# A change to a kernel

A Trainium2 kernel in raw Bass. Each change is traced through the code before it is run; then its result is given, and at the end why.

## The inputs

From the reference program:

~~~python
kernel_name = 'mk_decoder_preln_d1_seqx_r4_8e77e9'
~~~

The reference program's inputs, by name, type and shape:

~~~text
x: float32 [32, 128, 512]
ctx_1024: float32 [32, 128, 256]
fside_BxSx2_0: float32 [32, 128, 2]
L0_attn_Wq: float32 [512, 512]
L0_attn_Wk: float32 [512, 512]
L0_attn_Wv: float32 [512, 512]
L0_attn_Wo: float32 [512, 512]
L0_xattn_Wq: float32 [512, 512]
L0_xattn_Wkv: float32 [256, 1024]
L0_xattn_Wout: float32 [512, 512]
L0_xattn_bout: float32 [512]
L0_ffn_wq_gate: int32 [1408, 512]
L0_ffn_s_gate: float32 [1408]
L0_ffn_wq_up: int32 [1408, 512]
L0_ffn_s_up: float32 [1408]
L0_ffn_wq_down: int32 [512, 1408]
L0_ffn_s_down: float32 [512]
~~~

## The kernel

This version passes the check below. Parts that the changes do not touch are left out, as marked.

~~~python
import math
from contextlib import ExitStack, contextmanager
import numpy as np
import concourse.bass as bass
from concourse import mybir
P = 128
B = 32
D = 512
KT = D // P
CD = 256
CKT = CD // P
H1, DK1 = 16, 32
H2, DK2 = 32, 16
HID = 1408
HT = HID // P
G = 4
TPB = 4
NBLK = B // TPB
EPS = 1e-5
ZERO_POINT = 128.0
NEG = -1.0e30
THETA = 10000.0
HALF = 4
MAGIC = 12582912.0
TWO_PI = 2.0 * math.pi
PI_A = 6.28125
PI_B = float(np.float32(np.round((TWO_PI - PI_A) * 2.0 ** 20) / 2.0 ** 20))
PI_C = float(np.float32(TWO_PI - PI_A - PI_B))
NCONST = 2 * DK1 + 2
# ... lines 30 to 42 left out
def build_decoder(nc, x, ctx_in, pos, consts, wq1, wk1, wv1, wo1, wq2, wkv2, wo2, bout,
                  wg, sg, wu, su, wd, sd, out, x2_dram):
    fp32, fp32r, i32 = mybir.dt.float32, mybir.dt.float32r, mybir.dt.int32
    ALU = mybir.AluOpType
    ACT = mybir.ActivationFunctionType
    AX = mybir.AxisListType.X
    es = ExitStack()
    with es:
        shared_f, shared = two_types(nc, es, "shared", [P, 6, KT * D], fp32, fp32r)
        ident = es.enter_context(nc.sbuf_tensor("ident", [P, P], fp32))
        mhalf = es.enter_context(nc.sbuf_tensor("mhalf", [P, TPB], fp32))
        low_flag = es.enter_context(nc.sbuf_tensor("low_flag", [1, 1], i32))
        ffn = ffn_head_layout(shared_f, shared, i32, wg, wu, wd)
        ffn["low_flag"] = low_flag
        ffn["x2_out"] = es.enter_context(nc.semaphore("x2_stored"))
# ... lines 58 to 61 left out
PIECES = [(kind, j, min(2, HT - j)) for j in range(0, HT, 2) for kind in "gud"]
HEAD = 3
TURNS = B - 5
STEP = HID * D // P // TURNS
WINDOW = HID * D // P - (TURNS - 1) * STEP
EXACT = 1024.0
def piece_source(n, wg, wu, wd):
    kind, j, m = PIECES[n]
    if kind == "d":
        return wd[j * P:(j + m) * P, :].rearrange("(k p) n -> p k n", p=P)
    return {"g": wg, "u": wu}[kind][:, j * P:(j + m) * P].rearrange("(k p) n -> p k n", p=P)
def piece_view(n, flat):
    kind, j, m = PIECES[n]
    return flat.rearrange("p (k n) -> p k n", k=m if kind == "d" else KT)
def two_types(nc, es, name, shape, fp32, fp32r):
    with ExitStack() as first:
        loaded = first.enter_context(nc.sbuf_tensor(f"{name}_loaded", shape, fp32))
    return loaded, es.enter_context(nc.sbuf_tensor(name, shape, fp32r))
def ffn_head_layout(shared_f, shared, i32, wg, wu, wd):
    half = KT * D // 2
    return {
        "xn": shared_f[:, 0, :].rearrange("p (s d) -> p s d", s=TPB),
        "zT_h": shared[:, 1, :].rearrange("p (k t) -> p k t", k=KT),
        "zT_l": shared[:, 2, :].rearrange("p (k t) -> p k t", k=KT),
        "hi": [piece_view(n, shared[:, 3 + n, 0:half]) for n in range(HEAD)],
        "lo": [piece_view(n, shared[:, 3 + n, half:2 * half]) for n in range(HEAD)],
        "raw": [piece_view(n, shared_f[:, 3 + n, half:2 * half].bitcast(i32)) for n in range(HEAD)],
        "source": [piece_source(n, wg, wu, wd) for n in range(HEAD)],
    }
def block_rows(ap, nb):
    first = nb * TPB
    return ap[bass.ds(first, TPB), :, :].rearrange("s p d -> p s d")
def attention_phase(nc, fp32, fp32r, ALU, ACT, AX, x, ctx_in, pos, consts,
                    wq1, wk1, wv1, wo1, wq2, wkv2, wo2, bout, x2_dram, shared_f, shared, ident, mhalf_c, ffn):
    es = ExitStack()
    with es:
        def sb(name, shape, dt=fp32):
            return es.enter_context(nc.sbuf_tensor(name, shape, dt))
        def sem(name):
            return es.enter_context(nc.semaphore(name))
        WSRC = [("q1", wq1, KT, D), ("k1", wk1, KT, D), ("v1", wv1, KT, D), ("kv2", wkv2, CKT, 2 * D),
                ("o1", wo1, KT, D), ("q2", wq2, KT, D), ("o2", wo2, KT, D)]
        WHI = {n: shared[:, 2 * i, :].rearrange("p (k m) -> p k m", k=KT) for i, (n, _, _, _) in enumerate(WSRC[:3])}
        WLO = {n: shared[:, 2 * i + 1, :].rearrange("p (k m) -> p k m", k=KT) for i, (n, _, _, _) in enumerate(WSRC[:3])}
        LOADED = {n: shared_f[:, 2 * i + 1, :].rearrange("p (k m) -> p k m", k=KT) for i, (n, _, _, _) in enumerate(WSRC[:3])}
# ... lines 107 to 123 left out
        rope_buf = sb("rope_buf", [P, 6, D])
        RA = {n: rope_buf[:, j, :] for j, n in enumerate(("q1", "k1", "q2", "k2"))}
        RB = {n: rope_buf[:, 4 + j % 2, :] for j, n in enumerate(("q1", "k1", "q2", "k2"))}
        qT1, kT1 = sb("qT1", [P, KT, P]), sb("kT1", [P, KT, P])
# ... lines 128 to 137 left out
        cn, cn_h, cn_l = sb("cn", [P, KT, P]), sb("cn_h", [P, KT, P], fp32r), sb("cn_l", [P, KT, P], fp32r)
# ... lines 139 to 150 left out
        def whole(name):
            return LOADED[name][:, :, :]
        bank = [es.enter_context(nc.psum_tensor(f"bank{n}", [P, 512], fp32)) for n in range(8)]
        S = bank[0:G]
        PA, PB, PC, TC = bank[4:8]
        FZ = [S[0], S[1], PA, PC]
# ... lines 157 to 170 left out
        NAMES = ("q1", "k1", "q2", "k2")
        pj = {n: sem(f"proj_{n}_done") for n in NAMES + ("v1", "v2", "o1", "o2")}
        ab = {n: sem(f"rope_{n}_products") for n in NAMES}
        rot = {n: sem(f"rope_{n}_ready") for n in NAMES}
        rT_d = {n: sem(f"{n}_transposed") for n in NAMES}
        rT_r = {n: sem(f"{n}T_ready") for n in NAMES}
# ... lines 177 to 188 left out
        cn_r = {n: sem(f"ctxn{n}_ready") for n in (1, 2)}
        cn_hi = {n: sem(f"ctxn{n}_hi_ready") for n in (1, 2)}
        cn_lo = {n: sem(f"ctxn{n}_lo_ready") for n in (1, 2)}
# ... lines 192 to 200 left out
        block = es.enter_context(nc.Block())
        def wait(eng, s, value):
            if not isinstance(value, int) or value > 0:
                eng.wait_ge(s, value)
        def is_first(q):
            return isinstance(q, int) and q == 0
        def kind(u):
            return int(u[0])
        def nth(u, q):
            return q if u == "1" else 2 * q + (u == "2b")
        def head(u, c, i):
            if u == "1":
                return G * i + c
            j, odd = 2 * (u == "2b") + i // 2, i % 2
            return 2 * (G * j + c) + odd
        ORDER = [w[0] for w in WSRC]
        EARLY, LATE = ORDER[:3], ORDER[3:]
# ... lines 218 to 233 left out
        def _(sp):
# ... lines 235 to 242 left out
            def turn(sq, cq, nx, nz, oq):
# ... lines 244 to 247 left out
                if sq is not None:
                    wait(sp, cxT_lo, sq)
                    sp.dma_start(cx[:, :, :], ctx_in[sq, :, :, :]).then_inc(cx_in, 16)
                    wait(sp, x1_r, sq)
                    sp.dma_start(xB[:, :], x[sq, :, :]).then_inc(xb_in, 16)
                if nz is not None:
# ... lines 254 to 258 left out
            def load_ffn_head():
                sp.wait_ge(rng_p, 1)
                sp.dma_start(rng_line[:, :], rng_col[:, :]).then_inc(rng_row, 16)
                sp.wait_ge(pj["v1"], B)
                sp.wait_ge(x2_out, 16 * (B - 3))
                sp.dma_start(ffn["xn"], block_rows(x2_dram, 0)).then_inc(f_xn, 16)
                for n in range(HEAD):
                    sp.dma_start(ffn["raw"][n], ffn["source"][n]).then_inc(f_w[n], 16)
            schedule(turn, sp.Fori, before_last=load_ffn_head)
        @block.gpsimd
        def _(pool):
# ... lines 270 to 281 left out
            pool.affine_select(out=ident_b[:, :], in_=ident_b[:, :], compare_op=ALU.not_equal, fill=1.0,
                               base=0, pattern=[[-1, P]], channel_multiplier=1).then_inc(c_ready, 1)
            def rough_rstd(n, q):
                pool.wait_ge(ve_r[n], q + 1)
                pool.tensor_tensor(r0[n][:, :], ve[n][:, :], mhalf_c[:, 0:1], ALU.pow).then_inc(rs_r[n], 1)
            def rope_sum(n, q):
                wait(pool, ab[n], q + 1)
                pool.tensor_tensor(RA[n][:, :], RA[n][:, :], RB[n][:, :], ALU.add).then_inc(rot[n], 1)
            def spread(n, q, r, tile, h, w):
                wait(pool, ri_d[n], q)
                pool.wait_ge(ri_r[n], q + 1)
                pool.tensor_tensor(tile[:, :, :], r[:, :].unsqueeze(2).to_broadcast([P, h, w]),
                                   one_c[:, :].unsqueeze(2).to_broadcast([P, h, w]), ALU.mult).then_inc(rb_r[n], 1)
            def split_ctx(q):
                pool.wait_ge(cx_in, 16 * (q + 1))
                wait(pool, pj["v2"], q)
                pool.tensor_tensor(cxT_h[:, :, :], cx[:, :, :], one_c[:, :].unsqueeze(2).to_broadcast([P, CKT, P]),
                                   ALU.mult).then_inc(cxT_hi, 1)
                pool.wait_ge(cxT_hi, q + 1)
                pool.tensor_tensor(cxT_l[:, :, :], cx[:, :, :], cxT_h[:, :, :], ALU.subtract).then_inc(cxT_lo, 1)
            def ctx_low(n, q):
                pool.wait_ge(cn_r[n], q + 1)
                pool.tensor_tensor(cn_l[:, :, :], cn[:, :, :], cn_h[:, :, :], ALU.subtract).then_inc(cn_lo[n], 1)
            def turn(sq, cq, nx, nz, oq):
# ... lines 306 to 325 left out
                if cq is not None:
                    pool.wait_ge(x1_r, cq + 1)
                    wait(pool, x2_r, cq)
                    pool.tensor_tensor(x1B[:, :], x1A[:, :], bout_b[:, :], ALU.add).then_inc(x1b_r, 1)
                if sq is not None:
                    ctx_low(1, sq)
                if nx is not None and cq is not None:
                    rope_sum("q1", nx)
                if sq is not None:
                    if cq is not None:
                        rope_sum("k2", sq)
                    rough_rstd(2, sq)
                if nx is not None and sq is not None:
                    rope_sum("k1", nx)
                if cq is not None:
                    spread(2, cq, rinv2, rbc2, H2, DK2)
            rough_rstd(1, 0)
            pool.wait_ge(c_in, 32)
            schedule(turn, pool.Fori)
        @block.tensor
        def _(pe):
            def transpose4(dst, src, k=KT):
                for j in range(k):
                    last = nc.tensor.transpose(dst[:, j * P:(j + 1) * P], src(j), ident[:, :])
                return last
            def project(dst, th, tl, name, k, cols=slice(0, D), lo_ready=None, fresh=False):
                hi, lo = WHI[name], WLO[name]
                if fresh:
                    pe.wait_ge(w_hi, ORDER.index(name) + 1)
                n = 0
                for a, w in ((th, hi), (th, lo), (tl, hi)):
                    if fresh and w is lo:
                        pe.wait_ge(w_lo, ORDER.index(name) + 1)
                    if a is tl and lo_ready is not None:
                        pe.wait_ge(*lo_ready)
                    for j in range(k):
                        last = nc.tensor.matmul(dst[:, :], a[:, j, :], w[:, j, cols],
                                                start=(n == 0), stop=(n == 3 * k - 1))
                        n += 1
                return last
            def scores1():
                for c in range(G):
                    nc.tensor.matmul(S[c][:, :], ident_b[:, :], causal[:, :, :].rearrange("p g k -> p (g k)"),
                                     start=True, stop=False, skip_group_check=True)
                for j in range(KT):
                    for c in range(G):
                        rows = slice(DK1 * c, DK1 * (c + 1))
                        last = nc.tensor.matmul(S[c][:, j * P:(j + 1) * P], qT1[rows, j, :], kT1[rows, j, :],
                                                start=False, stop=True, skip_group_check=True)
                last.then_inc(s_done[1], 1)
            def scores2(u):
                for i in range(2):
                    j = 2 * (u == "2b") + i
                    for g in range(G):
                        rows = slice(2 * DK2 * g, 2 * DK2 * (g + 1))
                        last = nc.tensor.matmul(S[g][:, 2 * P * i:2 * P * (i + 1)], qT2[rows, j, :],
                                                kT2[rows, j, :, :].rearrange("p e t -> p (e t)"),
                                                start=True, stop=True, skip_group_check=True)
                last.then_inc(s_done[2], 1)
            def transpose_prob(u, q):
                for c in range(G):
                    pe.wait_ge(p_r[kind(u)], G * nth(u, q) + c + 1)
                    transpose4(S[c], lambda i, c=c: prob[:, c, i, :]).then_inc(pT_d[kind(u)], 1)
            def collect(u, q):
                pe.wait_ge(pTe_r[kind(u)], 2 * nth(u, q) + 2)
                pe.wait_ge(pTo_r[kind(u)], 2 * nth(u, q) + 2)
            def attend1():
                for j in range(KT):
                    for c in range(G):
                        h = head("1", c, j)
                        last = nc.tensor.matmul(PC[DK1 * c:DK1 * (c + 1), j * P:(j + 1) * P], v1[:, DK1 * h:DK1 * (h + 1)],
                                                probT[:, c, j, :], start=True, stop=True, skip_group_check=True)
                last.then_inc(av_d[1], 1)
            def attend2(u):
                for i in range(2):
                    j = 2 * (u == "2b") + i
                    for odd, v in enumerate((v2e, v2o)):
                        for g in range(G):
                            last = nc.tensor.matmul(PB[2 * DK2 * g:2 * DK2 * (g + 1), j * P:(j + 1) * P],
                                                    v[:, G * j + g, :, :].rearrange("p a d -> p (a d)"), probT[:, g, 2 * i + odd, :],
                                                    start=(j == 0 and odd == 0), stop=(odd == 1), skip_group_check=True)
                last.then_inc(av_d[2], 1)
            def columns(t):
                return lambda j: t[:, j * P:(j + 1) * P]
            def transpose_z1(q):
                pe.wait_ge(z_r[1], q + 1)
                transpose4(PC, columns(z1)).then_inc(zT_d[1], 1)
            def project_q1(nx):
                pe.wait_ge(zT_hi[1], nx + 1)
                project(PA, z1T_h, z1T_l, "q1", KT, lo_ready=(zT_lo[1], nx + 1)).then_inc(pj["q1"], 1)
            def first_projections():
                pe.wait_ge(zT_hi[1], 1)
                project(PA, z1T_h, z1T_l, "q1", KT, lo_ready=(zT_lo[1], 1), fresh=True).then_inc(pj["q1"], 1)
                project(TC, z1T_h, z1T_l, "k1", KT, fresh=True).then_inc(pj["k1"], 1)
                pe.wait_ge(zT_lo[1], 1)
                project(PC, z1T_h, z1T_l, "v1", KT, fresh=True).then_inc(pj["v1"], 1)
                pe.wait_ge(rot["q1"], 1)
                transpose4(PA, columns(RA["q1"])).then_inc(rT_d["q1"], 1)
                pe.wait_ge(rot["k1"], 1)
                transpose4(TC, columns(RA["k1"])).then_inc(rT_d["k1"], 1)
            def turn(sq, cq, nx, nz, oq):
                has_s, has_c, has_n, has_o = sq is not None, cq is not None, nx is not None, oq is not None
# ... lines 428 to 436 left out
                if has_s:
                    pe.wait_ge(rT_r["q1"], sq + 1)
                    pe.wait_ge(rT_r["k1"], sq + 1)
                    scores1()
                if is_first(sq):
                    pe.wait_ge(v1_r, 1)
                    transpose_z1(1)
                    project_q1(nx)
                    pe.wait_ge(cxT_lo, 1)
                    project(PB, cxT_h, cxT_l, "kv2", CKT, slice(0, D), fresh=True).then_inc(pj["k2"], 1)
                if has_o:
                    pe.wait_ge(rb_r[2], oq + 1)
                    if has_c:
                        pe.wait_ge(zT_hi[2], cq + 1)
                        pe.wait_ge(zT_lo[2], cq + 1)
                    transpose4(TC, columns(rbc2[:, :, :].rearrange("p h d -> p (h d)"))).then_inc(ri_d[2], 1)
                    attend2("2b")
                if has_c:
                    pe.wait_ge(zT_hi[2], cq + 1)
                    project(PA, z2T_h, z2T_l, "q2", KT, lo_ready=(zT_lo[2], cq + 1), fresh=is_first(cq)).then_inc(pj["q2"], 1)
                if has_o:
                    pe.wait_ge(cn_r[2], oq + 1)
                    project(PB, cn_h, cn_l, "o2", KT, lo_ready=(cn_lo[2], oq + 1), fresh=is_first(oq)).then_inc(pj["o2"], 1)
                if has_c:
                    if has_o:
                        pe.wait_ge(riT_r[2], oq + 1)
                    project(TC, cxT_h, cxT_l, "kv2", CKT, slice(D, 2 * D)).then_inc(pj["v2"], 1)
                    pe.wait_ge(rot["q2"], cq + 1)
                    transpose4(PA, columns(RA["q2"])).then_inc(rT_d["q2"], 1)
                if has_s:
                    transpose_prob("1", sq)
                    pe.wait_ge(rb_r[1], sq + 1)
                    if has_c:
                        pe.wait_ge(v2_r, cq + 1)
                    transpose4(TC, columns(rbc1[:, :, :].rearrange("p h d -> p (h d)"))).then_inc(ri_d[1], 1)
                if has_s:
                    collect("1", sq)
                if has_c:
                    pe.wait_ge(rT_r["q2"], cq + 1)
                    pe.wait_ge(rT_r["k2"], cq + 1)
                    scores2("2a")
                if has_s:
                    pe.wait_ge(v1_r, sq + 1)
                    if has_n:
                        pe.wait_ge(zT_hi[1], nx + 1)
                        pe.wait_ge(zT_lo[1], nx + 1)
                    attend1()
                if has_n and has_c:
                    project_q1(nx)
                if has_s and has_c:
                    pe.wait_ge(cxT_lo, sq + 1)
                    pe.wait_ge(riT_r[1], sq + 1)
                    project(TC, cxT_h, cxT_l, "kv2", CKT, slice(0, D)).then_inc(pj["k2"], 1)
                if has_s:
                    pe.wait_ge(cn_r[1], sq + 1)
                    project(PC, cn_h, cn_l, "o1", KT, lo_ready=(cn_lo[1], sq + 1), fresh=is_first(sq)).then_inc(pj["o1"], 1)
                if has_c:
                    transpose_prob("2a", cq)
                if has_n:
                    pe.wait_ge(rot["q1"], nx + 1)
                    transpose4(PA, columns(RA["q1"])).then_inc(rT_d["q1"], 1)
                if has_c:
                    collect("2a", cq)
                    scores2("2b")
                    if has_o:
                        pe.wait_ge(x2_r, oq + 1)
                    pe.wait_ge(v2_r, cq + 1)
                    attend2("2a")
                if has_n:
                    pe.wait_ge(rT_r["q1"], nx + 1)
                    project(PA, z1T_h, z1T_l, "k1", KT).then_inc(pj["k1"], 1)
                    if has_s:
                        pe.wait_ge(x1_r, sq + 1)
                    project(PC, z1T_h, z1T_l, "v1", KT).then_inc(pj["v1"], 1)
                if has_s:
                    pe.wait_ge(rot["k2"], sq + 1)
                    if is_first(sq):
                        pe.wait_ge(riT_r[1], 1)
                    transpose4(TC, columns(RA["k2"])).then_inc(rT_d["k2"], 1)
                if has_c:
                    transpose_prob("2b", cq)
                if has_n:
                    pe.wait_ge(rot["k1"], nx + 1)
                    transpose4(PA, columns(RA["k1"])).then_inc(rT_d["k1"], 1)
                if nz is not None:
                    pe.wait_ge(v1_r, nx + 1)
                    transpose_z1(nz)
                if has_s:
                    pe.wait_ge(z_r[2], sq + 1)
                    pe.wait_ge(rT_r["k2"], sq + 1)
                    transpose4(TC, columns(z2)).then_inc(zT_d[2], 1)
            def transpose_ffn_head():
                pe.wait_ge(f_z, 1)
                for k in range(KT):
                    for s in range(TPB):
                        last = nc.tensor.transpose(FZ[k][:, s * P:(s + 1) * P], ffn["xn"][:, s, k * P:(k + 1) * P], ident[:, :])
                    last.then_inc(f_zT, 1)
# ... lines 534 to 537 left out
        def _(act):
            def split_high(names):
                for name in names:
                    act.wait_ge(w_in[name], 16)
                    nc.scalar.activation(WHI[name][:, :, :], whole(name), ACT.Copy).then_inc(w_hi, 1)
            def flat(t):
                return t[:, :, :].rearrange("p k t -> p (k t)")
            def z1T_high(q):
                act.wait_ge(zT_d[1], q + 1)
                nc.scalar.activation(flat(z1T_h), PC[:, :], ACT.Copy).then_inc(zT_hi[1], 1)
            def exponentials(u, q):
                rs = (rsum1, rsum2)[kind(u) - 1]
                if u != "2b":
                    wait(act, ri_r[kind(u)], q)
                for c in range(G):
                    act.wait_ge(nmax_r[kind(u)], G * nth(u, q) + c + 1)
                    for i in range(G):
                        h = head(u, c, i)
                        last = nc.scalar.activation(prob[:, c, i, :], S[c][:, i * P:(i + 1) * P], ACT.Exp,
                                                    bias=nmax[:, c, i:i + 1], accum_out=rs[:, h:h + 1])
                    last.then_inc(p_r[kind(u)], 1)
            def odd_copies(u, q):
                for c in (1, 3):
                    act.wait_ge(pT_d[kind(u)], G * nth(u, q) + c + 1)
                    nc.scalar.activation(probT[:, c, :, :].rearrange("p g t -> p (g t)"), S[c][:, :], ACT.Copy).then_inc(pTo_r[kind(u)], 1)
            def turn(sq, cq, nx, nz, oq):
                has_s, has_c, has_n, has_o = sq is not None, cq is not None, nx is not None, oq is not None
                if not (has_s or has_c or has_n):
                    for k in range(KT):
                        act.wait_ge(f_zT, k + 1)
                        nc.scalar.activation(ffn["zT_h"][:, k, :], FZ[k][:, :], ACT.Copy).then_inc(f_zTh, 1)
                if has_o:
                    act.wait_ge(ri_d[2], oq + 1)
                    nc.scalar.activation(rT2[:, :], TC[:, :], ACT.Copy).then_inc(riT_r[2], 1)
                if has_s:
                    exponentials("1", sq)
                if has_c:
                    act.wait_ge(pj["v2"], cq + 1)
                    v2p = TC[:, :].rearrange("p (g a d) -> p g a d", a=2, d=DK2)
                    nc.scalar.activation(v2e[:, :, 0, :], v2p[:, :, 0, :], ACT.Copy)
                    nc.scalar.activation(v2o[:, :, 1, :], v2p[:, :, 1, :], ACT.Copy).then_inc(v2_r, 1)
                    act.wait_ge(rT_d["q2"], cq + 1)
                    nc.scalar.activation(flat(qT2), PA[:, :], ACT.Copy).then_inc(rT_r["q2"], 1)
                if has_s:
                    odd_copies("1", sq)
                    act.wait_ge(ri_d[1], sq + 1)
                    nc.scalar.activation(rT1[:, :], TC[:, :], ACT.Copy).then_inc(riT_r[1], 1)
                if has_c:
                    exponentials("2a", cq)
                    odd_copies("2a", cq)
                if has_n:
                    act.wait_ge(rT_d["q1"], nx + 1)
                    nc.scalar.activation(flat(qT1), PA[:, :], ACT.Copy).then_inc(rT_r["q1"], 1)
                if is_first(sq):
                    split_high(LATE[2:])
                if has_c:
                    exponentials("2b", cq)
                if has_n:
                    act.wait_ge(pj["v1"], nx + 1)
                    nc.scalar.activation(v1[:, :], PC[:, :], ACT.Copy).then_inc(v1_r, 1)
                if is_first(nx):
                    nc.scalar.activation(tables[:, 1:2], mhalf_c[:, 0:1], ACT.Exp)
                if has_c:
                    odd_copies("2b", cq)
                if nz is not None:
                    z1T_high(nz)
                if has_s:
                    act.wait_ge(zT_d[2], sq + 1)
                    nc.scalar.activation(flat(z2T_h), TC[:, :], ACT.Copy).then_inc(zT_hi[2], 1)
            act.wait_ge(c_ready, 3)
            nc.scalar.activation(tables[:, 0:1], mhalf_c[:, 0:1], ACT.Sin)
            z1T_high(0)
            split_high(EARLY[:1])
            act.wait_ge(tab, 1)
            nc.scalar.activation(ang_s[:, :], ang_s[:, :], ACT.Sin).then_inc(tab_act, 1)
            nc.scalar.activation(ang_c[:, :], ang_c[:, :], ACT.Sin).then_inc(tab_act, 1)
            split_high(EARLY[1:])
            split_high(LATE[:2])
            def split_ffn_head():
                for n in range(HEAD):
                    act.wait_ge(f_w[n], 16)
                    nc.scalar.activation(ffn["hi"][n], ffn["raw"][n], ACT.Copy, bias=-ZERO_POINT).then_inc(f_hi, 1)
            schedule(turn, act.Fori, after_last=split_ffn_head)
        @block.vector
        def _(dve):
            small = {"n": 0, "base": 0}
            def link(ins):
                small["n"] += 1
                ins.then_inc(dstep, 1)
                dve.wait_ge(dstep, small["base"] + small["n"])
            def flat(t):
                return t[:, :, :].rearrange("p k t -> p (k t)")
            def statistics(n, tile, q):
                link(nc.vector.bn_stats(st[n][:, :], tile[:, :]))
                dve.sem_inc(aggr, 1)
                nc.vector.bn_aggr(mv[n][:, :], st[n][:, :]).then_inc(mv_r[n], 1)
                dve.wait_ge(mv_r[n], q + 1)
                nc.vector.tensor_scalar(ve[n][:, :], mv[n][:, 1:2], EPS, None, ALU.add).then_inc(ve_r[n], 1)
            def normalise(n, tile, z, q):
                t = nt[n]
                dve.wait_ge(rs_r[n], q + 1)
                link(nc.vector.scalar_tensor_tensor(out=t[:, 1:2], in0=r0[n][:, :], scalar=ve[n][:, :], in1=r0[n][:, :],
                                                    op0=ALU.mult, op1=ALU.mult))
                link(nc.vector.tensor_scalar(t[:, 2:3], t[:, 1:2], -0.5, 1.5, ALU.mult, ALU.add))
                link(nc.vector.tensor_tensor(t[:, 3:4], t[:, 2:3], r0[n][:, :], ALU.mult))
                wait(dve, zT_d[n], q)
                nc.vector.tensor_scalar(z[:, :], tile[:, :], mv[n][:, 0:1], t[:, 3:4], ALU.subtract, ALU.mult)\
                    .then_inc(z_r[n], 1)
            def rope(n, q, src, w, cos, sin, scale):
                h = D // w
                dve.wait_ge(pj[n], q + 1)
                wait(dve, rT_d[n], q)
                if n in ("q1", "q2"):
                    wait(dve, rot[n.replace("q", "k")], q if n == "q1" else q + 1)
                else:
                    wait(dve, rot[n.replace("k", "q")], q + 1 if n == "k1" else q)
                nc.vector.scalar_tensor_tensor(
                    out=RA[n][:, :].rearrange("p (h j) -> p h j", j=w), in0=src[:, :].rearrange("p (h j) -> p h j", j=w),
                    scalar=scale, in1=cos.to_broadcast([P, h, w]), op0=ALU.mult, op1=ALU.mult)
                last = nc.vector.scalar_tensor_tensor(
                    out=RB[n][:, :].rearrange("p (h j e) -> p h j e", j=w // 2, e=2),
                    in0=src[:, :].rearrange("p (h j e) -> p h j e", j=w // 2, e=2)[:, :, :, ::-1], scalar=scale,
                    in1=sin.rearrange("p o (j e) -> p o j e", e=2).to_broadcast([P, h, w // 2, 2]),
                    op0=ALU.mult, op1=ALU.mult)
                last.then_inc(ab[n], 1)
            def ffn_statistics():
                dve.wait_ge(f_xn, 16)
                for s in range(TPB):
                    last = nc.vector.bn_stats(fst[:, s, :], ffn["xn"][:, s, :])
                link(last)
                for s in range(TPB):
                    last = nc.vector.bn_aggr(fmv[:, s, :], fst[:, s, :])
                last.then_inc(f_mv, 1)
                dve.wait_ge(f_mv, 1)
                nc.vector.tensor_scalar(fve[:, :], fmv[:, :, 1], EPS, None, ALU.add).then_inc(f_ve, 1)
            def ffn_normalise():
                dve.wait_ge(f_rs, 1)
                link(nc.vector.tensor_tensor(fnt[:, 0, :], fve[:, :], fr0[:, :], ALU.mult))
                link(nc.vector.tensor_tensor(fnt[:, 1, :], fnt[:, 0, :], fr0[:, :], ALU.mult))
                link(nc.vector.tensor_scalar(fnt[:, 2, :], fnt[:, 1, :], -0.5, 1.5, ALU.mult, ALU.add))
                link(nc.vector.tensor_tensor(fnt[:, 3, :], fnt[:, 2, :], fr0[:, :], ALU.mult))
                for s in range(TPB):
                    last = nc.vector.tensor_scalar(ffn["xn"][:, s, :], ffn["xn"][:, s, :], fmv[:, s, 0:1], fnt[:, 3, s:s + 1],
                                                   ALU.subtract, ALU.mult)
                last.then_inc(f_z, 1)
            cos1, sin1 = cst[:, 0:DK1].unsqueeze(1), cst[:, DK1:2 * DK1].unsqueeze(1)
            even, odd = cst[:, 2 * DK1:2 * DK1 + 1], cst[:, 2 * DK1 + 1:2 * DK1 + 2]
            def normalise_ctx(n, src, r):
                nc.vector.tensor_tensor(flat(cn_h), src[:, :], r[:, :], ALU.mult).then_inc(cn_hi[n], 1)
                nc.vector.tensor_tensor(flat(cn), src[:, :], r[:, :], ALU.mult).then_inc(cn_r[n], 1)
            def low(dst, src, hi, s):
                nc.vector.tensor_tensor(flat(dst), src, flat(hi), ALU.subtract).then_inc(s, 1)
            def row_maxima(u, q, banks):
                for c in banks:
                    dve.wait_ge(s_done[kind(u)], nth(u, q) + 1)
                    nc.vector.tensor_reduce(out=nmax[:, c, :], in_=S[c][:, :].rearrange("p (g k) -> p g k", g=G),
                                            op=ALU.max, axis=AX, negate=True).then_inc(nmax_r[kind(u)], 1)
            def even_copies(u, q):
                for c in (0, 2):
                    dve.wait_ge(pT_d[kind(u)], G * nth(u, q) + c + 1)
                    nc.vector.tensor_copy(probT[:, c, :, :].rearrange("p g t -> p (g t)"), S[c][:, :]).then_inc(pTe_r[kind(u)], 1)
            def z1T_low(q):
                dve.wait_ge(zT_hi[1], q + 1)
                low(z1T_l, PC[:, :], z1T_h, zT_lo[1])
            def key_copy(q):
                dve.wait_ge(rT_d["k1"], q + 1)
                nc.vector.tensor_copy(flat(kT1), (TC if is_first(q) else PA)[:, :]).then_inc(rT_r["k1"], 1)
            def row_sums(q):
                dve.wait_ge(p_r[1], G * (q + 1))
                wait(dve, rb_r[1], q)
                nc.vector.reciprocal(rinv1[:, :], rsum1[:, :]).then_inc(ri_r[1], 1)
            def first_copies():
                row_sums(0)
                even_copies("1", 0)
            def axial(q):
                return cos2[:, bass.ds(q, 1), :], sin2[:, bass.ds(q, 1), :]
            def turn(sq, cq, nx, nz, oq):
# ... lines 715 to 720 left out
                        dve.wait_ge(f_zTh, k + 1)
                        nc.vector.tensor_tensor(ffn["zT_l"][:, k, :], FZ[k][:, :], ffn["zT_h"][:, k, :], ALU.subtract).then_inc(f_zTl, 1)
                if is_first(nx):
                    rope("q1", nx, PA, DK1, cos1, sin1, DK1 ** -0.5)
                    split_low(EARLY[2:])
                    rope("k1", nx, TC, DK1, cos1, sin1, 1.0)
                    key_copy(nx)
                if has_s:
                    row_maxima("1", sq, range(G))
                if is_first(sq):
                    z1T_low(1)
                    split_low(["kv2"])
                    rope("q1", nx, PA, DK1, cos1, sin1, DK1 ** -0.5)
                    first_copies()
                if has_o:
                    dve.wait_ge(riT_r[2], oq + 1)
                    dve.wait_ge(av_d[2], 2 * oq + 2)
                    normalise_ctx(2, PB, rT2)
# ... lines 739 to 746 left out
                if has_o:
                    dve.wait_ge(pj["o2"], oq + 1)
                    dve.wait_ge(x1b_r, oq + 1)
                    wait(dve, x2_out, 16 * oq)
                    nc.vector.tensor_tensor(x2[:, :], PB[:, :], x1B[:, :], ALU.add).then_inc(x2_r, 1)
                if nz is not None:
# ... lines 753 to 760 left out
                if has_s:
                    dve.wait_ge(riT_r[1], sq + 1)
                    dve.wait_ge(av_d[1], sq + 1)
                    normalise_ctx(1, PC, rT1)
                if has_c:
                    row_maxima("2a", cq, (2, 3))
                if has_n and has_c:
                    rope("q1", nx, PA, DK1, cos1, sin1, DK1 ** -0.5)
                if has_s and has_c:
                    rope("k2", sq, TC, DK2, *axial(sq), 1.0)
                if has_s:
                    dve.wait_ge(pj["o1"], sq + 1)
                    dve.wait_ge(xb_in, 16 * (sq + 1))
                    wait(dve, x1b_r, sq)
                    nc.vector.tensor_tensor(x1A[:, :], PC[:, :], xB[:, :], ALU.add).then_inc(x1_r, 1)
                if has_c:
                    even_copies("2a", cq)
                if has_s:
                    dve.wait_ge(x1_r, sq + 1)
                    statistics(2, x1A, sq)
                if has_c:
                    row_maxima("2b", cq, range(G))
                if has_s:
                    normalise(2, x1A, z2, sq)
                if in_loop:
                    dve.wait_ge(rng_in, 48 * (cq - 1))
                    nc.vector.tensor_reduce(out=rng[:, bass.ds(cq - 2, 1)], in_=window[:, :, :].rearrange("p a n -> p (a n)"),
                                            op=ALU.max, axis=AX, apply_absolute_value=True).then_inc(rng_r, 1)
                if has_c and not has_s:
# ... lines 790 to 794 left out
                if has_s:
                    dve.wait_ge(rT_d["k2"], sq + 1)
                    nc.vector.tensor_scalar(kT2[:, :, 0, :], TC[:, :].rearrange("p (k t) -> p k t", k=KT), even, None, ALU.mult)
                    nc.vector.tensor_scalar(kT2[:, :, 1, :], TC[:, :].rearrange("p (k t) -> p k t", k=KT), odd, None, ALU.mult)\
                        .then_inc(rT_r["k2"], 1)
                if has_c:
                    even_copies("2b", cq)
                if has_n and has_s:
                    key_copy(nx)
                if nz is not None and has_s:
                    z1T_low(nz)
                if has_s:
                    dve.wait_ge(zT_hi[2], sq + 1)
                    low(z2T_l, TC[:, :], z2T_h, zT_lo[2])
                if has_c:
                    dve.wait_ge(p_r[2], 2 * G * (cq + 1))
                    wait(dve, rb_r[2], cq)
                    nc.vector.reciprocal(rinv2[:, :], rsum2[:, :]).then_inc(ri_r[2], 1)
                if in_loop:
                    assert small["n"] == LOOP_STEPS
                    small["base"], small["n"] = 0, before["n"] + LOOP_STEPS * (B - 5)
            def split_low(names):
                for name in names:
                    dve.wait_ge(w_hi, ORDER.index(name) + 1)
                    nc.vector.tensor_tensor(WLO[name][:, :, :], whole(name), WHI[name][:, :, :], ALU.subtract)\
                        .then_inc(w_lo, 1)
            LOOP_STEPS = 8
# ... lines 822 to 838 left out
            def rotary_table():
                dve.wait_ge(tab_act, 2)
                flat_s = ang_s[:, :].rearrange("p (b j) -> p b j", b=B)
                flat_c = ang_c[:, :].rearrange("p (b j) -> p b j", b=B)
                c2 = cos2[:, :, :].rearrange("p b (j e) -> p b j e", e=2)
                s2 = sin2[:, :, :].rearrange("p b (j e) -> p b j e", e=2)
                nc.vector.tensor_copy(c2[:, :, :, 0], flat_c)
                nc.vector.tensor_copy(c2[:, :, :, 1], flat_c)
                nc.vector.tensor_scalar(s2[:, :, :, 0], flat_s, -1.0, None, ALU.mult)
                link(nc.vector.tensor_copy(s2[:, :, :, 1], flat_s))
# ... lines 849 to 859 left out
            def turns_of(a, b):
                before["n"] = small["n"]
                with dve.Fori(a, b) as c:
                    yield c
            def reduce_windows():
                dve.wait_ge(rng_r, TURNS + 1)
                nc.vector.tensor_reduce(out=rng_col[:, :], in_=rng[:, :], op=ALU.max, axis=AX).then_inc(rng_p, 1)
            def split_ffn_head():
                dve.wait_ge(rng_row, 16)
                nc.vector.tensor_reduce(out=rng_max[:, :], in_=rng_line[:, :], op=ALU.max, axis=AX).then_inc(rng_m, 1)
                dve.wait_ge(rng_m, 1)
                nc.vector.tensor_scalar(ffn["low_flag"][:, :], rng_max[:, :], EXACT, None, ALU.is_gt).then_inc(rng_flag, 1)
                for n in range(HEAD):
                    dve.wait_ge(f_hi, n + 1)
                    nc.vector.scalar_tensor_tensor(out=ffn["lo"][n], in0=ffn["raw"][n], scalar=ZERO_POINT, in1=ffn["hi"][n],
                                                   op0=ALU.subtract, op1=ALU.subtract).then_inc(f_lo, 1)
# ... lines 876 to 878 left out
def ffn_phase(nc, fp32, fp32r, i32, ALU, ACT, x2_dram, wg, sg, wu, su, wd, sd, out, ident, mhalf, ffn):
    es = ExitStack()
    with es:
        def sb(name, shape, dt=fp32):
            return es.enter_context(nc.sbuf_tensor(name, shape, dt))
        def sem(name):
            return es.enter_context(nc.semaphore(name))
        T = TPB * P
# ... lines 887 to 905 left out
        bank = [es.enter_context(nc.psum_tensor(f"fbank{n}", [P, 512], fp32)) for n in range(8)]
        DN = bank[0:TPB]
        GT = [bank[4], bank[6]]
        UP = [bank[5], bank[7]]
        TZ = [bank[6], bank[7], bank[4], bank[5]]
# ... lines 911 to 921 left out
        block = es.enter_context(nc.Block())
        def wait(eng, s, value):
            if not isinstance(value, int) or value > 0:
                eng.wait_ge(s, value)
        def pieces_at(j):
            return range(3 * (j // 2 + 1), min(3 * (j // 2 + 2), len(PIECES))) if j % 2 == 0 else ()
        def schedule(program, fori):
            program(0, 1, True)
            with fori(1, NBLK - 1) as nb:
                program(nb, nb + 1, False)
            program(NBLK - 1, None, False)
        @block.sync
        def _(sp):
# ... lines 935 to 937 left out
            def load_pieces(a, b):
                for n in range(a, b):
                    sp.dma_start(raw[n], piece_source(n, wg, wu, wd)).then_inc(w_in[n], 16)
            load_pieces(HEAD, 3 * HEAD)
            sp.wait_ge(ffn["x2_out"], 16 * B)
            def program(nb, nx, first):
                wait(sp, stored, 16 * nb)
                sp.dma_start(xr[:, :, :], block_rows(x2_dram, nb)).then_inc(xr_in, 16)
                if nx is not None:
                    wait(sp, zT_d, KT * nb)
                    sp.dma_start(xn[:, :, :], block_rows(x2_dram, nx)).then_inc(xn_in, 16)
                if first:
                    load_pieces(3 * HEAD, len(PIECES))
                sp.wait_ge(y_r, TPB * (nb + 1))
                sp.dma_start(block_rows(out, nb), xr[:, :, :]).then_inc(stored, 16)
# ... lines 953 to 955 left out
        def _(pool):
            def rough_rstd(q):
                pool.wait_ge(ve_r, q + 1)
                pool.tensor_tensor(r0[:, :], ve[:, :], mhalf[:, :], ALU.pow).then_inc(rs_r, 1)
            def program(nb, nx, first):
                if nx is not None:
                    rough_rstd(nb)
                pool.wait_ge(xr_in, 16 * (nb + 1))
                for s in range(TPB):
                    pool.wait_ge(ys_r, TPB * nb + s + 1)
                    pool.tensor_tensor(xr[:, s, :], xr[:, s, :], ys[s % 2][:, :], ALU.add).then_inc(y_r, 1)
            schedule(program, pool.Fori)
# ... lines 968 to 996 left out
            def transpose_tile(k, nx):
                for s in range(TPB):
                    last = nc.tensor.transpose(TZ[k][:, s * P:(s + 1) * P], xn[:, s, k * P:(k + 1) * P], ident[:, :])
                last.then_inc(zT_d, 1)
# ... lines 1001 to 1045 left out
            def split_hi(n):
                act.wait_ge(w_in[n], 16)
                nc.scalar.activation(hi[n], raw[n], ACT.Copy, bias=-ZERO_POINT).then_inc(w_hi, 1)
            def zT_high(k, nb):
                act.wait_ge(zT_d, KT * nb + k + 1)
                nc.scalar.activation(zT_h[:, k, :], TZ[k][:, :], ACT.Copy).then_inc(zT_hr, 1)
# ... lines 1052 to 1072 left out
        def _(dve):
            def split_lo(n):
                dve.wait_ge(w_hi, n - HEAD + 1)
                nc.vector.scalar_tensor_tensor(out=lo[n], in0=raw[n], scalar=ZERO_POINT, in1=hi[n],
                                               op0=ALU.subtract, op1=ALU.subtract).then_inc(w_lo, 1)
            NSTEP = 4
            def statistics(q):
                dve.wait_ge(xn_in, 16 * (q + 1))
                for s in range(TPB):
                    last = nc.vector.bn_stats(st[:, s, :], xn[:, s, :])
                last.then_inc(dstep, 1)
                dve.wait_ge(dstep, NSTEP * q + 1)
                dve.sem_inc(aggr, 1)
                for s in range(TPB):
                    last = nc.vector.bn_aggr(mv[:, s, :], st[:, s, :])
                last.then_inc(mv_r, 1)
                dve.wait_ge(mv_r, q + 1)
                nc.vector.tensor_scalar(ve[:, :], mv[:, :, 1], EPS, None, ALU.add).then_inc(ve_r, 1)
            def normalise(q):
                dve.wait_ge(rs_r, q + 1)
                nc.vector.tensor_tensor(nt[:, 0, :], ve[:, :], r0[:, :], ALU.mult).then_inc(dstep, 1)
                dve.wait_ge(dstep, NSTEP * q + 2)
                nc.vector.tensor_tensor(nt[:, 1, :], nt[:, 0, :], r0[:, :], ALU.mult).then_inc(dstep, 1)
                dve.wait_ge(dstep, NSTEP * q + 3)
                nc.vector.tensor_scalar(nt[:, 2, :], nt[:, 1, :], -0.5, 1.5, ALU.mult, ALU.add).then_inc(dstep, 1)
                dve.wait_ge(dstep, NSTEP * q + 4)
                nc.vector.tensor_tensor(nt[:, 3, :], nt[:, 2, :], r0[:, :], ALU.mult).then_inc(rstd_r, 1)
                dve.wait_ge(rstd_r, q + 1)
                for s in range(TPB):
                    last = nc.vector.tensor_scalar(xn[:, s, :], xn[:, s, :], mv[:, s, 0:1], nt[:, 3, s:s + 1],
                                                   ALU.subtract, ALU.mult)
                last.then_inc(z_r, 1)
            def zT_low(k, q):
                dve.wait_ge(zT_hr, KT * q + k + 1)
                nc.vector.tensor_tensor(zT_l[:, k, :], TZ[k][:, :], zT_h[:, k, :], ALU.subtract).then_inc(zT_lr, 1)
# ... lines 1108 to 1136 left out
def kernel(**inputs):
# ... lines 1138 to 1140 left out
    def c(v):
        return np.ascontiguousarray(v)
# ... lines 1143 to 1152 left out
    t = {n: nc.dram_tensor(f"in_{n}", v.shape, mybir.dt.from_np(v.dtype), kind="ExternalInput").ap() for n, v in arrays.items()}
    out = nc.dram_tensor("out", (B, P, D), mybir.dt.float32, kind="ExternalOutput").ap()
    x2_dram = nc.dram_tensor("x2_scratch", (B, P, D), mybir.dt.float32, kind="Internal").ap()
# ... lines 1156 to 1161 left out
~~~

## The check

Each version is built for the chip and then run in the instruction-level simulator with its race detector on. The run must end, and the outputs must be finite and agree with the reference within bounds. A version can fail by a data race, a semaphore race, a deadlock, NaN or inf, wrong values, a read of memory that it has not written, or a refusal by the build. The simulator fills memory that was never written with NaN and refuses most reads of bytes that still belong to an earlier tile. The race detector takes semaphore waits and drains, with what follows from them, as order. Queue order serves between TensorE's matmuls and transposes, except in the row-tile case below; on another engine it does not order a compute instruction's write after an earlier compute instruction's read, whatever the distance. It also counts as data races, when nothing orders them, two engines on one PSUM bank and 32-partition quadrant, reads included; two matmuls from different row tiles of one tiling mode into one bank and quadrant; and two Pool instructions in which different Q7 cores both read or both write the same 16 partitions, the cores being counted from each operand's start partition. A wait on an engine's compute instruction covers its earlier compute instructions. Most reads of SBUF or PSUM bytes last written under another tensor's name are refused, padding included.

## Change 1, to the kernel above

~~~diff
--- before.py
+++ after.py
@@ -332,9 +332,9 @@
                 if nx is not None and cq is not None:
                     rope_sum("q1", nx)
                 if sq is not None:
+                    rough_rstd(2, sq)
                     if cq is not None:
                         rope_sum("k2", sq)
-                    rough_rstd(2, sq)
                 if nx is not None and sq is not None:
                     rope_sum("k1", nx)
                 if cq is not None:
@@ -445,12 +445,12 @@
                     pe.wait_ge(cxT_lo, 1)
                     project(PB, cxT_h, cxT_l, "kv2", CKT, slice(0, D), fresh=True).then_inc(pj["k2"], 1)
                 if has_o:
+                    attend2("2b")
                     pe.wait_ge(rb_r[2], oq + 1)
                     if has_c:
                         pe.wait_ge(zT_hi[2], cq + 1)
                         pe.wait_ge(zT_lo[2], cq + 1)
                     transpose4(TC, columns(rbc2[:, :, :].rearrange("p h d -> p (h d)"))).then_inc(ri_d[2], 1)
-                    attend2("2b")
                 if has_c:
                     pe.wait_ge(zT_hi[2], cq + 1)
                     project(PA, z2T_h, z2T_l, "q2", KT, lo_ready=(zT_lo[2], cq + 1), fresh=is_first(cq)).then_inc(pj["q2"], 1)
@@ -483,18 +483,18 @@
                     attend1()
                 if has_n and has_c:
                     project_q1(nx)
+                if has_s:
+                    pe.wait_ge(cn_r[1], sq + 1)
+                    project(PC, cn_h, cn_l, "o1", KT, lo_ready=(cn_lo[1], sq + 1), fresh=is_first(sq)).then_inc(pj["o1"], 1)
+                if has_c:
+                    transpose_prob("2a", cq)
+                if has_n:
+                    pe.wait_ge(rot["q1"], nx + 1)
+                    transpose4(PA, columns(RA["q1"])).then_inc(rT_d["q1"], 1)
                 if has_s and has_c:
                     pe.wait_ge(cxT_lo, sq + 1)
                     pe.wait_ge(riT_r[1], sq + 1)
                     project(TC, cxT_h, cxT_l, "kv2", CKT, slice(0, D)).then_inc(pj["k2"], 1)
-                if has_s:
-                    pe.wait_ge(cn_r[1], sq + 1)
-                    project(PC, cn_h, cn_l, "o1", KT, lo_ready=(cn_lo[1], sq + 1), fresh=is_first(sq)).then_inc(pj["o1"], 1)
-                if has_c:
-                    transpose_prob("2a", cq)
-                if has_n:
-                    pe.wait_ge(rot["q1"], nx + 1)
-                    transpose4(PA, columns(RA["q1"])).then_inc(rT_d["q1"], 1)
                 if has_c:
                     collect("2a", cq)
                     scores2("2b")
@@ -513,11 +513,11 @@
                     if is_first(sq):
                         pe.wait_ge(riT_r[1], 1)
                     transpose4(TC, columns(RA["k2"])).then_inc(rT_d["k2"], 1)
-                if has_c:
-                    transpose_prob("2b", cq)
                 if has_n:
                     pe.wait_ge(rot["k1"], nx + 1)
                     transpose4(PA, columns(RA["k1"])).then_inc(rT_d["k1"], 1)
+                if has_c:
+                    transpose_prob("2b", cq)
                 if nz is not None:
                     pe.wait_ge(v1_r, nx + 1)
                     transpose_z1(nz)
@@ -545,11 +545,11 @@
             def z1T_high(q):
                 act.wait_ge(zT_d[1], q + 1)
                 nc.scalar.activation(flat(z1T_h), PC[:, :], ACT.Copy).then_inc(zT_hi[1], 1)
-            def exponentials(u, q):
+            def exponentials(u, q, banks=range(G)):
                 rs = (rsum1, rsum2)[kind(u) - 1]
-                if u != "2b":
+                if u != "2b" and 0 in banks:
                     wait(act, ri_r[kind(u)], q)
-                for c in range(G):
+                for c in banks:
                     act.wait_ge(nmax_r[kind(u)], G * nth(u, q) + c + 1)
                     for i in range(G):
                         h = head(u, c, i)
@@ -566,11 +566,13 @@
                     for k in range(KT):
                         act.wait_ge(f_zT, k + 1)
                         nc.scalar.activation(ffn["zT_h"][:, k, :], FZ[k][:, :], ACT.Copy).then_inc(f_zTh, 1)
+                if has_s:
+                    exponentials("1", sq, (0,))
                 if has_o:
                     act.wait_ge(ri_d[2], oq + 1)
                     nc.scalar.activation(rT2[:, :], TC[:, :], ACT.Copy).then_inc(riT_r[2], 1)
                 if has_s:
-                    exponentials("1", sq)
+                    exponentials("1", sq, (1, 2, 3))
                 if has_c:
                     act.wait_ge(pj["v2"], cq + 1)
                     v2p = TC[:, :].rearrange("p (g a d) -> p g a d", a=2, d=DK2)
@@ -595,6 +597,9 @@
                 if has_n:
                     act.wait_ge(pj["v1"], nx + 1)
                     nc.scalar.activation(v1[:, :], PC[:, :], ACT.Copy).then_inc(v1_r, 1)
+                if has_n:
+                    act.wait_ge(rT_d["k1"], nx + 1)
+                    nc.scalar.activation(flat(kT1), (TC if is_first(nx) else PA)[:, :], ACT.Copy).then_inc(rT_r["k1"], 1)
                 if is_first(nx):
                     nc.scalar.activation(tables[:, 1:2], mhalf_c[:, 0:1], ACT.Exp)
                 if has_c:
@@ -699,9 +704,6 @@
             def z1T_low(q):
                 dve.wait_ge(zT_hi[1], q + 1)
                 low(z1T_l, PC[:, :], z1T_h, zT_lo[1])
-            def key_copy(q):
-                dve.wait_ge(rT_d["k1"], q + 1)
-                nc.vector.tensor_copy(flat(kT1), (TC if is_first(q) else PA)[:, :]).then_inc(rT_r["k1"], 1)
             def row_sums(q):
                 dve.wait_ge(p_r[1], G * (q + 1))
                 wait(dve, rb_r[1], q)
@@ -724,7 +726,6 @@
                     rope("q1", nx, PA, DK1, cos1, sin1, DK1 ** -0.5)
                     split_low(EARLY[2:])
                     rope("k1", nx, TC, DK1, cos1, sin1, 1.0)
-                    key_copy(nx)
                 if has_s:
                     row_maxima("1", sq, range(G))
                 if is_first(sq):
@@ -766,8 +767,6 @@
                     row_maxima("2a", cq, (2, 3))
                 if has_n and has_c:
                     rope("q1", nx, PA, DK1, cos1, sin1, DK1 ** -0.5)
-                if has_s and has_c:
-                    rope("k2", sq, TC, DK2, *axial(sq), 1.0)
                 if has_s:
                     dve.wait_ge(pj["o1"], sq + 1)
                     dve.wait_ge(xb_in, 16 * (sq + 1))
@@ -780,6 +779,8 @@
                     statistics(2, x1A, sq)
                 if has_c:
                     row_maxima("2b", cq, range(G))
+                if has_s and has_c:
+                    rope("k2", sq, TC, DK2, *axial(sq), 1.0)
                 if has_s:
                     normalise(2, x1A, z2, sq)
                 if in_loop:
@@ -799,8 +800,6 @@
                         .then_inc(rT_r["k2"], 1)
                 if has_c:
                     even_copies("2b", cq)
-                if has_n and has_s:
-                    key_copy(nx)
                 if nz is not None and has_s:
                     z1T_low(nz)
                 if has_s:
~~~

### Trace

1. Hunks in order.
   - Pool `turn`: `rough_rstd(2, sq)` moves before `rope_sum("k2", sq)` (r0/ve, RA/RB of k2, `rs_r[2]`, `rot["k2"]`).
   - PE: `attend2("2b")` moves before the `rb_r[2]`, `zT_hi[2]` and `zT_lo[2]` waits and the TC transpose (PB, TC).
   - PE: the k2 projection into TC moves after o1, `transpose_prob("2a")` and the q1 transpose.
   - PE: the k1 transpose (PA) moves before `transpose_prob("2b")`.
   - ACT: `exponentials` takes `banks`; bank 0 of unit "1" runs before the rT2 copy.
   - ACT gains the kT1 copy (`rT_d["k1"]`, `rT_r["k1"]`); DVE loses `key_copy` in three places.
   - DVE: `rope("k2")` moves from after `rope("q1")` to after `row_maxima("2b")`, before `normalise(2)`.

2. PE, `attend2("2b")` earlier. It writes columns 256..511 of PB and reads probT and v2e/v2o. Do the removed preceding waits protect these? `rb_r[2]` concerns rbc2 and `zT_*[2]` concerns TC; the TC transpose stays behind both. PB was started in the same group sequence by `attend2("2a")`, which follows `x2_r >= oq+1` of the preceding output. Column blocks j=2,3 have `start=(j == 0 and odd == 0)` false, so no bits are cleared in between. The collection of "2b" lies in lines 428 to 436, which are left out; the printed order shows scores1 still before the moved call. Closed for the printed operands.

3. ACT, bank 0 exponentials before rT2. Does writing `prob[:, 0]` meet PE still reading the earlier turn's prob? The call waits `nmax_r[1] >= 4*sq+1`, DVE raises it after `s_done[1] >= sq+1`, and PE issues `scores1` after the previous turn's `transpose_prob("2b")`. The chain covers those reads. Could it cycle? DVE performs `row_maxima("1")` before its `riT_r[2]` wait, so nothing there needs rT2. `0 in banks` keeps the `ri_r[1]` wait on the first part. Closed.

4. ACT, kT1 copy. Source is PA (TC for nx = 0), PSUM read by ScalarE, SBUF write, legal. Who writes PA next? `project(PA, ..., "q2")` in the next turn, after `zT_hi[2] >= cq+1`, an ACT instruction issued after the kT1 copy, so its wait covers it. For nx = 0, PE writes TC only after scores1's `rT_r["k1"] >= 1`. Old kT1 readers: scores1 precedes the k1 transpose on PE, and `rT_d["k1"] >= nx+1` covers them. Does ACT block PE? The copy sits before `odd_copies("2b")`, and the k1 transpose now sits before `transpose_prob("2b")`, while `exponentials("2b")` is earlier on ACT. No cycle.

5. PE, k2 projection later. TC was last read by the rT1 copy; `riT_r[1] >= sq+1` is still waited. TC is next written by the k2 transpose, after `rot["k2"]`, which follows the DVE read. DVE now runs `even_copies("2a")`, `statistics`, `row_maxima("2b")`, then `rope("k2")`. `row_maxima("2b")` needs `scores2("2b")`, which needs `collect("2a")`, which needs even copies (earlier on DVE) and odd copies on ACT. `statistics(2)` needs x1A from o1, which PE now does before k2. Pool: `rough_rstd(2)` waits `ve_r[2]` from those statistics, then `rope_sum("k2")` waits `ab["k2"]`; DVE's `normalise` waits `rs_r[2]`, available already. The queues advance; no deadlock here.

6. The rope buffers. `RB = rope_buf[:, 4 + j % 2, :]` over ("q1","k1","q2","k2") gives q1 → 4, k1 → 5, q2 → 4, k2 → 5. So k1 and k2 share slot 5: Pool's `rope_sum("k2", sq)` reads slot 5, and DVE's `rope("k1", nx)` writes it. Which wait puts the write after the read?

   First, where is `rope("k1")` in a middle turn? It needs `pj["k1"] >= nx+1`; PE makes k1 only after `collect("2a", cq)`, which needs DVE's `even_copies("2a", cq)`. On DVE everything from there to the end of `turn` is printed except lines 790 to 794, and `rope("k1")` must precede the k1 transpose and hence this turn's `even_copies("2b")` in the new code. So the call lies in the stretch at 790 to 794, after `normalise(2)` and before `dve.wait_ge(rT_d["k2"], sq + 1)`. What else stands in those five lines is left out; the waits inside `rope` itself are printed.

7. Middle turn by hand: cq = 10, sq = 11, nx = 12. DVE: `rope("k2", 11)` writes RB slot 5 and raises `ab["k2"]` to 12. Pool then runs `rope_sum("k2", 11)`, reading slot 5, raising `rot["k2"]` to 12. DVE goes on to `normalise(2)`, waiting `rs_r[2] >= 12`.
   - Before the change, Pool's order was k2 sum, then `rough_rstd(2)`; `rs_r[2] >= 12` covered the k2 sum, so DVE was past the slot 5 read.
   - After the change Pool's order is `rough_rstd(2)`, then the k2 sum. `rs_r[2] >= 12` can be met before the sum starts; it covers only the earlier Pool work, such as the q1 sum.

   The waits in `rope("k1", 12)`:
   - `pj["k1"] >= 13`: on PE the k1 projection stands before `pe.wait_ge(rot["k2"], sq + 1)`. Its preceding waits are `rT_r["q1"]`, `rot["q1"]`, `cn_r[1]`, `p_r[2]`, `pTe_r`/`pTo_r`, `v2_r`, `riT_r[1]`; none follows the k2 sum of this turn.
   - `rT_d["k1"] >= 12`: the preceding turn's transpose.
   - `rot["q1"] >= 13`: `rope_sum("q1", 12)`, issued on Pool before both `rough_rstd(2)` and the k2 sum.

   The intervening `rng_in >= 48*(cq-1)` = 432 concerns range windows, and its producer is not printed. The window loads offer no printed link to the k2 sum. The wait on `rT_d["k2"] >= 12`, which would follow the sum through PE, comes only after `rope("k1")`.

8. Does the opposite pairing hold, so that slot 5 fails in one place only? `rope("k2", 11)` waits `rot["q2"] >= 11`, the sum of q2 for cq = 10, on Pool after the preceding turn's k1 sum; that read is covered. Slot 4: `rope("q1", 12)` waits `pj["q1"]`, which PE raises after `rot["q2"]`; `rope("q2")` waits `rot["k2"]`, and Pool still does the q1 sum before the k2 sum. Both are covered.

9. Is queue or engine behaviour an order here? The Trainium skill's architecture page says that engines run in parallel and synchronize only through semaphores. DVE writing slot 5 while Pool reads it is therefore unordered, and the detector judges by waits rather than timing. Had the write landed early, the k2 sum would also take k1 products.

10. Weighing. The PE, ACT and kT1 moves close. The fault is the lost cover of `rs_r[2]` over `rope_sum("k2")`, present in each steady turn that has both sq and nx. No deadlock or build refusal was found ahead of it. The forecast is a data race on `rope_buf` slot 5 between Pool's k2 read and DVE's k1 write; the remaining doubt is an unseen wait in lines 790 to 794.

Verdict before the run: it fails with a data race (chance of passing: 8 in 100).

### Result

The version failed with a data race.

~~~text
RaceCondition: Single-core race (core 0)
WRITE(rope_buf) without proper synchronization with prior op READ(rope_buf) which is Pool instruction #38, but this WRITE is only synchronized with Pool instructions through #37.
Prior Instruction I-221 :  PL TensorTensor wait:S[rope_k2_products]>=2 out=[dt.float32@rope_buf_set+1536:[[3072, 128], [1, 512]]] in=[dt.float32@rope_buf_set+1536:[[3072, 128], [1, 512]], dt.float32@rope_buf_set+2560:[[3072, 128], [1, 512]]] op=AluOpType.add  update:S[rope_k2_ready]++1
Current Instruction I-3170 : DVE TensorScalarPtr out=[dt.float32@rope_buf_set+2560:[[3072, 128], [1, 512]]] in=[dt.float32@bank4_set+1:[[512, 128], [2, 256], [-1, 2]], 1, dt.float32@cst_set+32:[[66, 128], [0, 16], [1, 32]]] op0=AluOpType.mult reverse0=False op1=AluOpType.mult reverse1=False apply_transpose=False is_tensor_scalar_addr=False is_scalar_tensor_tensor=True is_tensor_tensor_scan=False negate_second_output=False  update:S[rope_k1_products]++1
~~~

## Trying a fix

Step 7 found it: Pool #38 is `rope_sum("k2", 1)`, #37 the `rough_rstd(2, 1)` covered by `rs_r[2]`, and I-3170 `rope("k1", 2)` writing slot 5 (+2560). That write needs `rot["k2"] >= 2`; a wait inside `rope` keeps the new Pool order.

~~~diff
--- before.py
+++ after.py
@@ -657,4 +657,6 @@
                 else:
                     wait(dve, rot[n.replace("k", "q")], q + 1 if n == "k1" else q)
+                    if n == "k1":
+                        wait(dve, rot["k2"], q)
                 nc.vector.scalar_tensor_tensor(
                     out=RA[n][:, :].rearrange("p (h j) -> p h j", j=w), in0=src[:, :].rearrange("p (h j) -> p h j", j=w),
~~~

With nx = sq + 1, the count q equals sq + 1, so the k1 write follows the k2 read; q = 0 skips the wait. In steady turns DVE issues the k2 products and statistics first, so Pool can advance. For nx = 1, o1 precedes k1 on PE and needs `ctx_low`, which likely follows the left-out first k2 sum. The left-out schedule, or a hidden second fault, is the remaining risk. Chance of passing: 86 in 100.

The patched version passed the check.

The run confirms that `wait(dve, rot["k2"], q)` orders the k1 write after the k2 read without a deadlock. It proves no hunk alone, and the patched version was not run on a chip. The patch cures the fault and gives up overlap of that sum with k1's products. Restoring Pool's order would also mend it, undoing that hunk. The forecast guessed at left-out lines for nx = sq + 1 and the first k2 sum.

## Why change 1 failed

The rule comes from the stated check: only waits, drains and what follows from them order two engines. A wait on an engine's compute instruction covers its earlier compute instructions, not its later ones. In the passing kernel the wait in `normalise(2)` protected the read, because the k2 sum stood first on Pool. The Trainium skill's architecture page calls unsynced concurrent access a real hazard, so a chip could sum k1 products into k2 (not run).

The trace in hindsight. The forecast was right. Step 7 decided it, after step 6 found the shared slot. The trace worked cq = 10; the message shows the same pair already at sq = 1. Step 6 inferred that `rope("k1")` stands in the left-out lines after `if has_c and not has_s:`; step 7 dismissed `rng_in` without its producer; step 2 left the "2b" collection unseen, and step 8's place for the q2 sum on Pool is unprinted too. The list of PE waits in step 7 is not complete: it leaves out, for example, `cn_lo[1]`, which Pool raises before the k2 sum, and `x2_r`; the message shows that nothing covers the sum. The first result settles the doubt of step 10: no unseen wait covers the read. The patched version passed, so no second fault showed behind it.

To carry over. When two instructions on one engine are swapped, list every wait elsewhere on the one that now comes first, and check which accesses of the other were protected only because it came before; buffers shared through index arithmetic, such as `4 + j % 2`, are easy to miss.
